# A change to a kernel

A Trainium2 kernel in raw Bass. Each change is traced through the code before it is run; then its result is given, and at the end why.

## The inputs

From the reference program:

~~~python
kernel_name = 'mk_seq_postln_d1_jaxref_r4_3dbb13'
~~~

The reference program's inputs, by name, type and shape:

~~~text
L0_attn_u: float32 [2, 2048, 256]
L0_attn_in_proj_w: float32 [256, 1288]
L0_attn_conv_weight: float32 [768, 1, 4]
L0_attn_conv_bias: float32 [768]
L0_attn_dt_bias: float32 [8]
L0_attn_A_log: float32 [8]
L0_attn_D_param: float32 [8]
L0_attn_norm_weight: float32 [512]
L0_attn_out_proj_w: float32 [512, 256]
L0_ffn_Wr: float32 [256, 8]
L0_ffn_W1: float32 [8, 256, 1024]
L0_ffn_b1: float32 [8, 1024]
L0_ffn_W2: float32 [8, 1024, 256]
L0_ffn_b2: float32 [8, 256]
~~~

## The kernel

This version passes the check below. Parts that the changes do not touch are left out, as marked.

~~~python
from contextlib import ExitStack
import numpy as np
import concourse.bass as bass
from concourse import mybir
ALU = mybir.AluOpType
ACT = mybir.ActivationFunctionType
AX = mybir.AxisListType.X
F32 = mybir.dt.float32
I32 = mybir.dt.int32
P = 128
NB, L, D = 2, 2048, 256
DI, NS, NH, HD = 512, 128, 8, 64
TAPS = 4
NPROJ = 2 * DI + 2 * NS + NH
XT_TILES = (DI + 2 * NS) // P
XD_TILES = DI // P
NE, FF = 8, 1024
EPS = 1e-5
T = NB * L
NC = T // P
BLOCKS = T // P + NE
LATE = 3
KD, KF, KI = D // P, FF // P, DI // P
M_ID, M_LE, M_GT, M_LT = range(4)
N_MASKS = 4
CW = N_MASKS * P + BLOCKS + NE + NC + P
FILLS = 7
CONV = (TAPS - 1) * XT_TILES
SP_STEPS = 20
TABLES = 2
ROUTE_ONEHOT = 8
def constants():
    k, m = np.arange(P)[:, None], np.arange(P)[None, :]
    masks = [k == m, k <= m, k > m, k < m]
    c, rest = np.zeros((P, CW), np.float32), N_MASKS * P
    for n, mask in enumerate(masks):
        c[:, n * P:(n + 1) * P] = mask
    c[:, rest:rest + BLOCKS] = np.arange(BLOCKS)
    c[:, rest + BLOCKS:rest + BLOCKS + NE] = NE - np.arange(NE)
    chunk = np.arange(NC)
    c[:, rest + BLOCKS + NE:CW - P] = (chunk % NB) * L + (chunk // NB) * P + k + 1
    c[:, CW - P:] = np.arange(P)
    return c
def wait(eng, sem, n):
    if not isinstance(n, int) or n > 0:
        eng.wait_ge(sem, n)
def settled(eng, turns):
    eng.sem_inc(turns, 1)
def edge(eng, sem, c, n):
    if isinstance(c, int):
        wait(eng, sem, n)
def on(c):
    return not isinstance(c, int) or 0 <= c < NC
def mamba_steps(eng, step, first):
    peeled, lag = 8, 6
    for t in range(first, peeled):
        step(t, t % 2)
    with eng.Fori(peeled // 2, NC // 2 - 1) as j:
        for par in range(2):
            step(2 * j + par, par)
    for t in range(NC - 2, NC + lag):
        step(t, t % 2)
def pre_steps(eng, pair_step):
    for pair in range(4):
        pair_step(pair, pair)
    with eng.Fori(1, NC // 8) as q:
        for r in range(4):
            pair_step(4 * q + r, r)
def block_steps(eng, step, first, last, before=None):
    for i in range(first, 8):
        step(i, i % 4, None)
    with eng.Fori(2, BLOCKS // 4 - 1) as j:
        held = before(j) if before else None
        for r in range(4):
            step(4 * j + r, r, held)
    for i in range(BLOCKS - 4, last):
        step(i, i % 4, None)
def build(nc, u, in_proj_w, conv_w, conv_b, dt_bias, a_log, d_param, norm_w, out_proj_w,
          wr, w1, b1, w2, b2, consts, out):
    x1_rows = nc.dram_tensor("x1_rows", [T + 1, D], F32, kind="Internal").ap()
    ctx = ExitStack()
    with ctx:
        wsize = KD * FF + KF * D
        wtotal = NE * wsize
        arena = ctx.enter_context(nc.sbuf_tensor("arena", [P, 53100], F32))
        at = [0]
        def carve(*shape):
            n = int(np.prod(shape))
            v = arena[:, at[0]:at[0] + n]
            at[0] += n
            if len(shape) == 2:
                v = v.rearrange("p (a b) -> p a b", a=shape[0])
            elif len(shape) == 3:
                v = v.rearrange("p (a b c) -> p a b c", a=shape[0], b=shape[1])
            return v
# ... lines 96 to 100 left out
        ident = masks[:, M_ID, :]
# ... lines 102 to 106 left out
        half_neg = carve(2)
        logits = carve(NC, NE)
        wr_sb = carve(KD, NE)
# ... lines 110 to 138 left out
        GT = 4
# ... lines 140 to 145 left out
        w_in = carve(KD, NPROJ)
        w_out = carve(KI, D)
# ... lines 148 to 159 left out
        uT = [carve(KD, P) for _ in range(2)]
        u_res = [carve(D) for _ in range(2)]
        xs = [carve(XT_TILES, P) for _ in range(2)]
        zs = [carve(DI) for _ in range(2)]
        xdt = [carve(NH, HD) for _ in range(2)]
        state = [carve(NH, HD) for _ in range(2)]
        sdec = [carve(NH, HD) for _ in range(2)]
        y = [carve(NH, HD) for _ in range(2)]
        yT = carve(KI, P)
        x1T = carve(KD, P)
        cbm = [carve(P) for _ in range(2)]
        b_sb = [carve(P) for _ in range(2)]
        ssq = carve(2)
        rms = carve(2)
        bst = [carve(6) for _ in range(2)]
        mv = [carve(2) for _ in range(2)]
# ... lines 176 to 181 left out
        xdd = [carve(NH, HD) for _ in range(2)]
# ... lines 183 to 185 left out
        em = [carve(NH, P) for _ in range(2)]
        junk = carve(DI)
        touch = carve(1)
# ... lines 189 to 199 left out
        bank = [ctx.enter_context(nc.psum_tensor(f"bank{n}", [P, 512], F32)) for n in range(8)]
        def sem(name):
            return ctx.enter_context(nc.semaphore(name))
# ... lines 203 to 209 left out
        s_pool_turns, s_dve_turns, s_sp_turns = sem("pool_turns"), sem("dve_turns"), sem("sp_turns")
# ... lines 211 to 222 left out
        s_ures = [sem(f"u_res_loaded{n}") for n in range(2)]
        s_x1st = [sem(f"x1_stored{n}") for n in range(2)]
        q_table = sem("table_touched")
        q_ut, q_ute = sem("u_and_x1_transposed"), sem("uT_and_x1T_ready")
        q_inx, q_xbe, q_tap, q_halo = sem("xbc_product"), sem("xbc_ready"), sem("last_tap_ready"), sem("halo_copied")
        q_conv, q_silx = sem("conv_steps"), sem("xs_ready")
        q_inz, q_silz = sem("z_product"), sem("zs_ready")
        q_xt, q_xte = sem("x_transposed"), sem("x_ready")
        q_bc, q_be, q_cbm = sem("b_and_cb"), sem("b_ready"), sem("cb_masked")
        q_ub, q_seg, q_exp, q_m = sem("a_mask_ready"), sem("segment_sums"), sem("decay_ready"), sem("m_ready")
        q_xdt, q_xdd, q_xd = sem("xdt_ready"), sem("xdd_ready"), sem("xD_ready")
        q_y, q_yv, q_sq = sem("y_products"), sem("y_steps"), sem("y_squared")
        q_st, q_sd, q_s = sem("state_product"), sem("state_decayed"), sem("state_updated")
        q_rms, q_yt, q_yte = sem("rms_steps"), sem("y_transposed"), sem("yT_ready")
        q_op, q_r, q_rstd, q_x1 = sem("out_product"), sem("residual_steps"), sem("rstd_steps"), sem("x1_ready")
        q_lg, q_lge = sem("logit_product"), sem("logits_ready")
# ... lines 239 to 247 left out
        def chunk_rows(c, par):
            return (c - par) * (P // 2) + par * L
        def heads(all_chunks, c, n=HD):
            return (all_chunks[:, bass.ds(c, 1), :].rearrange("p o h -> p (o h)").unsqueeze(2)
                    .broadcast_to([P, NH, n]))
        block = ctx.enter_context(nc.Block())
        @block.sync
        def _(sp):
            sp.dma_start(w_in[:, :, :], in_proj_w.rearrange("(k p) n -> p k n", p=P)).then_inc(s_param, 16)
            sp.dma_start(cst, consts).then_inc(s_const, 16)
            sp.dma_start(dtb_row, dt_bias.partition_broadcast(P)).then_inc(s_param, 16)
            sp.dma_start(negA, a_log.partition_broadcast(P)).then_inc(s_param, 16)
            def load_pair(pair, r):
                wait(sp, s_pre_t, pair - 3)
                sp.dma_start(pre_u[r], u[:, bass.ds(pair * P, P), :].rearrange("b p d -> p b d")).then_inc(s_pre_u[r], 16)
            pre_steps(sp, load_pair)
            sp.dma_start(w_out[:, :, :], out_proj_w.rearrange("(k p) n -> p k n", p=P)).then_inc(s_param2, 16)
            sp.dma_start(nw_col, norm_w).then_inc(s_param2, 16)
            sp.dma_start(cw_sb[:, :, :], conv_w).then_inc(s_param2, 16)
            sp.dma_start(cb_sb, conv_b).then_inc(s_param2, 16)
            sp.dma_start(d_row, d_param.partition_broadcast(P)).then_inc(s_param2, 16)
            sp.dma_start(wr_sb[:, :, :], wr.rearrange("(k p) e -> p k e", p=P)).then_inc(s_param2, 16)
            sp.wait_ge(s_fill, 1)
            sp.dma_start(x1_rows[T:T + 1, :], zrow[0:1, :]).then_inc(s_zrow, 16)
            def step(t, par):
                if on(t - 5):
                    wait(sp, q_x1, t - 4)
                    settled(sp, s_sp_turns)
                    sp.dma_start(x1_rows[bass.ds(chunk_rows(t - 5, 1 - par), P), :], u_res[1 - par]
                                 ).then_inc(s_x1st[1 - par], 16)
                if on(t + 2):
                    wait(sp, q_ut, t + 1)
                    c = t + 2
                    sp.dma_start(u_in[par], u[par, bass.ds((c - par) * (P // 2), P), :]).then_inc(s_uin[par], 16)
                c, p = t - 3, 1 - par
                if on(c):
                    if not isinstance(t, int) or t >= 5:
                        wait(sp, q_ut, t + 2)
                    wait(sp, s_x1st[p], 8 * (c - 2 - p) + 16)
                    settled(sp, s_sp_turns)
                    sp.dma_start(u_res[p], u[p, bass.ds((c - p) * (P // 2), P), :]).then_inc(s_ures[p], 16)
            mamba_steps(sp, step, -2)
            sp.wait_ge(q_lge, NC)
            sp.wait_ge(q_s, NC)
            sp.wait_ge(q_x1, NC)
            sp.wait_ge(q_sq, NC)
# ... lines 294 to 301 left out
        def _(pool):
            pool.memset(zrow, 0.0).then_inc(s_fill, 1)
            pool.memset(ones, 1.0).then_inc(s_fill, 1)
            pool.memset(half_neg, -0.5).then_inc(s_fill, 1)
            pool.memset(state[0][:, :, :], 0.0).then_inc(s_fill, 1)
            pool.memset(state[1][:, :, :], 0.0).then_inc(s_fill, 1)
            for par in range(2):
                pool.memset(xbc[par][:, :, 0:TAPS - 1], 0.0).then_inc(s_fill, 1)
# ... lines 310 to 314 left out
            def step(t, par):
                c, p = t - 1, 1 - par
                if on(c):
                    wait(pool, q_xte, c + 1)
                    wait(pool, q_st, c - 1)
                    pool.tensor_tensor(xdd[p], x_sb[p], heads(dd_all, c), ALU.mult).then_inc(q_xdd, 1)
                    wait(pool, q_yv, 4 * (c - 1))
                    pool.tensor_tensor(xD[p], x_sb[p], d_row.unsqueeze(2).broadcast_to([P, NH, HD]),
                                       ALU.mult).then_inc(q_xd, 1)
                c, p = t, par
                if on(c):
                    wait(pool, q_seg, c - 1)
                    pool.tensor_tensor(ub[p], heads(a_all, c, P), masks[:, M_LE, :].unsqueeze(1)
                                       .broadcast_to([P, NH, P]), ALU.mult).then_inc(q_ub, 1)
                c, p = t - 2, par
                if on(c):
                    wait(pool, q_s, c - 1)
                    pool.tensor_tensor(sdec[p], state[p], heads(cd_all, c), ALU.mult).then_inc(q_sd, 1)
                c, p = t - 3, 1 - par
                if on(c):
                    wait(pool, q_sq, c + 1)
                    wait(pool, q_r, 3 * (c - 2) + 1)
                    settled(pool, s_pool_turns)
                    pool.tensor_scalar(rms[:, p:p + 1], ssq[:, p:p + 1], 1.0 / DI, EPS, ALU.mult, ALU.add
                                       ).then_inc(q_rms, 1)
                    wait(pool, q_rms, 2 * c + 1)
                    pool.tensor_tensor(rms[:, p:p + 1], rms[:, p:p + 1], half_neg[:, 0:1], ALU.pow).then_inc(q_rms, 1)
                c, p = t - 4, par
                if on(c):
                    wait(pool, q_r, 3 * c + 3)
                    wait(pool, q_x1, c - 1)
                    settled(pool, s_pool_turns)
                    pool.tensor_scalar(rstd[:, p:p + 1], mv[p][:, 1:2], EPS, None, ALU.add).then_inc(q_rstd, 1)
                    wait(pool, q_rstd, 2 * c + 1)
                    pool.tensor_tensor(rstd[:, p:p + 1], rstd[:, p:p + 1], half_neg[:, 0:1], ALU.pow
                                       ).then_inc(q_rstd, 1)
            mamba_steps(pool, step, 0)
            pool.wait_ge(s_route, 1)
# ... lines 353 to 356 left out
            def bstep(i, r, held):
                ok = lambda k: not isinstance(k, int) or 0 <= k < BLOCKS
                if ok(i + 2):
                    c, q = i + 2, (r + 2) % 4
                    wait(pool, g_y, c - 3)
                    pool.tensor_copy(idx_col[q], idx_i[:, bass.ds(c, 1)]).then_inc(g_idx, 1)
                    wait(pool, g_idx, c + 1)
                    settled(pool, s_pool_turns)
# ... lines 365 to 367 left out
                if ok(i - 1):
# ... lines 369 to 372 left out
                    settled(pool, s_pool_turns)
                    pool.tensor_scalar(rstd2[p][:, 0:1], mv2[p][:, 1:2], EPS, None, ALU.add).then_inc(g_rs, 1)
                    wait(pool, g_rs, 2 * c + 1)
                    pool.tensor_tensor(rstd2[p][:, 1:2], rstd2[p][:, 0:1], half_neg[:, 0:1], ALU.pow
                                       ).then_inc(g_rs, 1)
                if ok(i - 2):
                    c, q = i - 2, (r - 2) % 4
                    wait(pool, g_out[q], 4 * (c - q))
                    pool.tensor_copy(idx_out[q], idx_i[:, bass.ds(c, 1)]).then_inc(g_oidx, 1)
                    wait(pool, g_oidx, c + 1)
                    wait(pool, g_y, c + 1)
# ... lines 384 to 390 left out
        def _(pe):
            pe.wait_ge(s_const, 16)
            pe.wait_ge(s_param, 48)
            def pre_pair(pair, r):
# ... lines 395 to 397 left out
                for b in range(NB):
                    for k in range(KD):
                        mm = pe.transpose(bank[p][:, (b * KD + k) * P:(b * KD + k + 1) * P],
                                          pre_u[r][:, b, k * P:(k + 1) * P], ident)
                mm.then_inc(s_pre_t, 1)
                pe.wait_ge(s_pre_ev, pair + 1)
                for b in range(NB):
                    for k in range(KD):
                        mm = pe.matmul(bank[2][:, bass.ds(pair * (NB * NH) + b * NH, NH)],
                                       pre_uT[p][:, b * KD + k, :], w_in[:, k, NPROJ - NH:NPROJ],
                                       start=(k == 0), stop=(k == KD - 1))
                mm.then_inc(s_pre_dt, 1)
            pre_steps(pe, pre_pair)
            pe.wait_ge(s_sp, SP_STEPS)
            flat = lambda v: v.rearrange("p c h -> p (c h)")
            pe.wait_ge(s_fill, FILLS)
            pe.matmul(bank[3][:, 0:NC * NH], masks[:, M_LE, :], flat(a_all), start=True, stop=True)
            pe.matmul(bank[4][:, 0:NC * NH], masks[:, M_GT, :], flat(a_all), start=True, stop=True)
            pe.matmul(bank[5][:, 0:NC * NH], ones, flat(a_all), start=True, stop=True).then_inc(s_sums, 1)
            pe.wait_ge(s_pre, 1)
            pe.wait_ge(s_sumx, 3)
            pe.wait_ge(s_param2, 96)
            pe.wait_ge(s_wout, 1)
            def turn(c, behind):
                return min(c + behind, NC) if isinstance(c, int) else c + behind
            def step(t, par):
                c, p = t - 1, 1 - par
                if on(c):
                    wait(pe, q_yte, c - 2)
                    edge(pe, q_silz, c, c)
                    for k in range(KD):
                        mm = pe.matmul(bank[2][:, :], uT[p][:, k, :], w_in[:, k, 0:DI], start=(k == 0), stop=(k == KD - 1))
                    mm.then_inc(q_inz, 1)
                c, p = t, par
                if on(c):
                    wait(pe, q_ute, c + 1)
                    wait(pe, q_tap, c)
                    for m in range(XT_TILES):
                        lo = DI + m * P
                        for k in range(KD):
                            mm = pe.matmul(bank[m // 3][:, (m % 3) * P:(m % 3 + 1) * P], w_in[:, k, lo:lo + P],
                                           uT[p][:, k, :], start=(k == 0), stop=(k == KD - 1))
                    mm.then_inc(q_inx, 1)
                c, p = t - 1, 1 - par
                if on(c):
                    wait(pe, q_ub, c + 1)
                    wait(pe, q_yv, 4 * (c - 2) + 2)
                    edge(pe, q_exp, c, c)
                    for n in range(2):
                        mm = pe.matmul(bank[5 + n][:, :], masks[:, M_GT, :],
                                       ub[p][:, 4 * n:4 * n + 4, :].rearrange("p h l -> p (h l)"), start=True, stop=True)
                    mm.then_inc(q_seg, 1)
                    wait(pe, q_silx, c + 1)
                    wait(pe, q_s, c - 1)
                    edge(pe, q_xte, c, c)
                    for m in range(XD_TILES):
                        mm = pe.transpose(bank[4][:, m * P:(m + 1) * P], xs[p][:, m, :], ident)
                    mm.then_inc(q_xt, 1)
                    wait(pe, q_lge, c - 5)
                    edge(pe, q_be, c, c)
                    edge(pe, q_cbm, c, c)
                    pe.transpose(bank[7][:, 0:P], xs[p][:, XD_TILES, :], ident)
                    pe.matmul(bank[7][:, P:2 * P], xs[p][:, XD_TILES, :], xs[p][:, XD_TILES + 1, :],
                              start=True, stop=True).then_inc(q_bc, 1)
                c, p = t - 4, par
                if on(c):
                    wait(pe, q_yte, c + 1)
                    wait(pe, q_r, 3 * (c - 1) + 1)
                    for k in range(KI):
                        mm = pe.matmul(bank[3][:, 0:D], yT[:, k, :], w_out[:, k, :], start=(k == 0), stop=(k == KI - 1))
                    mm.then_inc(q_op, 1)
                c, p = t - 3, 1 - par
                if on(c):
                    wait(pe, q_yv, 4 * c + 4)
                    wait(pe, q_silz, turn(c, 3))
                    edge(pe, q_yte, c, c)
                    yf = y[p].rearrange("p h d -> p (h d)")
                    for k in range(KI):
                        mm = pe.transpose(bank[2][:, k * P:(k + 1) * P], yf[:, k * P:(k + 1) * P], ident)
                    mm.then_inc(q_yt, 1)
                c, p = t - 2, par
                if on(c):
                    wait(pe, q_m, c + 1)
                    wait(pe, q_xdt, c + 1)
                    wait(pe, q_exp, turn(c, 2))
                    edge(pe, q_yv, c, 4 * (c - 1) + 2)
                    for h in range(NH):
                        pe.matmul(bank[5][:, h * HD:(h + 1) * HD], em[p][:, h, :], xdt[p][:, h, :], start=True, stop=True)
                    wait(pe, q_s, c - 1)
                    pe.matmul(bank[6][:, :], xs[p][:, XD_TILES + 1, :], state[p].rearrange("p h d -> p (h d)"),
                              start=True, stop=True).then_inc(q_y, 1)
                    wait(pe, q_xdd, c + 1)
                    wait(pe, q_be, c + 1)
                    wait(pe, q_xte, turn(c, 2))
                    edge(pe, q_s, c, c)
                    pe.matmul(bank[4][:, :], b_sb[p], xdd[p].rearrange("p h d -> p (h d)"),
                              start=True, stop=True).then_inc(q_st, 1)
                c, p = t - 6, par
                if on(c):
                    wait(pe, q_ute, t + 1)
                    wait(pe, q_be, turn(c, 6))
                    wait(pe, q_cbm, turn(c, 6))
                    edge(pe, q_lge, c, c)
                    for k in range(KD):
                        mm = pe.matmul(bank[7][:, 0:NE], x1T[:, k, :], wr_sb[:, k, :], start=(k == 0), stop=(k == KD - 1))
                    mm.then_inc(q_lg, 1)
                if on(t + 1) or on(t - 5):
                    edge(pe, q_ute, t, t + 1)
                    if on(t):
                        wait(pe, q_tap, t + 1)
                    if on(t + 1):
                        wait(pe, s_uin[1 - par], 8 * (t + par) + 16)
                        for k in range(KD):
                            mm = pe.transpose(bank[0][:, k * P:(k + 1) * P], u_in[1 - par][:, k * P:(k + 1) * P], ident)
                    if on(t - 5):
                        wait(pe, q_x1, t - 4)
                        for k in range(KD):
                            mm = pe.transpose(bank[0][:, D + k * P:D + (k + 1) * P], u_res[1 - par][:, k * P:(k + 1) * P],
                                              ident)
                    mm.then_inc(q_ut, 1)
            mamba_steps(pe, step, -1)
            pe.wait_ge(s_rv, ROUTE_ONEHOT)
            pe.wait_ge(q_lge, NC)
            pe.matmul(bank[0][:, 0:NC * NE], masks[:, M_LT, :], flat(onehot), start=True, stop=True)
            pe.matmul(bank[1][:, 0:NC * NE], ones, flat(onehot), start=True, stop=True).then_inc(s_rp, 1)
            for c in range(NC):
                if c % GT == 0:
                    pe.wait_ge(s_ohs, 3 * (c // GT + 1))
                mm = pe.matmul(bank[2][:, 0:2 * BLOCKS], oh_slot[:, c % GT, :], oh_blk[:, :, c % GT, :],
                               start=(c == 0), stop=(c == NC - 1))
                if c % GT == GT - 1:
                    mm.then_inc(s_inv, 1)
            pe.wait_ge(s_route, 1)
            pe.wait_ge(s_early, 32 * (NE - LATE))
            pe.wait_ge(s_late, 32 * LATE + 32)
            def experts(j):
                return [pe.value_load(eb_i[0:1, bass.ds(4 * j + r, 1)], min_val=0, max_val=NE - 1)
                        for r in range(-1, 4)]
            def bstep(i, r, held):
                ok = lambda k: not isinstance(k, int) or 0 <= k < BLOCKS
                def expert(k, n):
                    if held is not None:
                        return held[n + 1]
                    return pe.value_load(eb_i[0:1, k:k + 1], min_val=0, max_val=NE - 1)
                if ok(i + 1):
# ... lines 543 to 545 left out
                    for k in range(KD):
                        mm = pe.transpose(bank[0][:, k * P:(k + 1) * P], xg[q][:, k * P:(k + 1) * P], ident)
                    mm.then_inc(g_xt, 1)
                if ok(i - 1):
# ... lines 550 to 552 left out
                    for k in range(KF):
                        mm = pe.transpose(bank[3 + k // 4][:, (k % 4) * P:(k % 4 + 1) * P],
                                          h_sb[p][:, k * P:(k + 1) * P], ident)
                    mm.then_inc(g_ht, 1)
                if ok(i):
# ... lines 558 to 561 left out
                    for n in range(2):
                        for k in range(KD):
                            mm = pe.matmul(bank[(1, 6)[p] + n][:, :], xgT[p][:, k, :],
                                           w1_sb[:, bass.ds(e, 1), k, n * 512:(n + 1) * 512]
                                           .rearrange("p o f -> p (o f)"), start=(k == 0), stop=(k == KD - 1))
                        mm.then_inc(g_w1, 1)
                if ok(i - 1):
# ... lines 569 to 572 left out
                    for k in range(KF):
                        mm = pe.matmul(bank[5][:, 0:D], hT[:, k, :], w2_sb[:, bass.ds(e, 1), k, :]
                                       .rearrange("p o d -> p (o d)"), start=(k == 0), stop=(k == KF - 1))
                    mm.then_inc(g_w2, 1)
            block_steps(pe, bstep, -1, BLOCKS + 1, experts)
        @block.scalar
        def _(act):
            act.wait_ge(s_param, 48)
            act.activation(negA, negA, ACT.Exp).then_inc(s_negA, 1)
            def pre_pair(pair, r):
                act.wait_ge(s_pre_t, pair + 1)
                wait(act, s_pre_dt, pair - 1)
                act.copy(pre_uT[r % 2].rearrange("p k t -> p (k t)"), bank[r % 2][:, :]).then_inc(s_pre_ev, 1)
            pre_steps(act, pre_pair)
            for e in range(NE - LATE):
                act.dma_start(w1_sb[:, e, :, :], w1[e].rearrange("(k p) f -> p k f", p=P)).then_inc(s_early, 16)
                act.dma_start(w2_sb[:, e, :, :], w2[e].rearrange("(k p) d -> p k d", p=P)).then_inc(s_early, 16)
            act.wait_ge(s_sp, 2)
            act.activation(dta, dta, ACT.Exp, scale=-1.0).then_inc(s_spx, 1)
            act.wait_ge(s_sums, 1)
            flat = lambda v: v.rearrange("p c h -> p (c h)")
            act.activation(flat(e_all), bank[3][:, 0:NC * NH], ACT.Exp).then_inc(s_sumx, 1)
            act.activation(flat(dd_all), bank[4][:, 0:NC * NH], ACT.Exp).then_inc(s_sumx, 1)
            act.activation(flat(cd_all), bank[5][:, 0:NC * NH], ACT.Exp).then_inc(s_sumx, 1)
            act.wait_ge(s_pre, 1)
            act.wait_ge(s_fill, FILLS)
            def step(t, par):
                c, p = t - 1, 1 - par
                if on(c):
                    wait(act, q_inz, c + 1)
                    wait(act, q_yv, 4 * (c - 1))
                    act.activation(zs[p], bank[2][:, :], ACT.Silu).then_inc(q_silz, 1)
                if on(t):
                    wait(act, q_table, TABLES * t)
                    act.activation(touch, half_neg[:, 0:1], ACT.Exp).then_inc(q_table, 1)
                c, p = t, par
                if on(c):
                    wait(act, q_inx, c + 1)
                    wait(act, q_halo, c - 1)
                    for n in range(2):
                        act.copy(xbc[p][:, 3 * n:3 * n + 3, TAPS - 1:], bank[n][:, 0:3 * P]
                                 .rearrange("p (m t) -> p m t", m=3)).then_inc(q_xbe, 1)
                    wait(act, q_silx, c - 1)
                    for m in range(XT_TILES):
                        mm = act.activation(cv[p][:, m, :], bank[m // 3][:, (m % 3) * P:(m % 3 + 1) * P], ACT.Identity,
                                            bias=cb_sb[:, m:m + 1], scale=cw_sb[:, m, TAPS - 1:TAPS])
                    mm.then_inc(q_tap, 1)
                c, p = t - 1, 1 - par
                if on(c):
                    wait(act, q_seg, c + 1)
                    wait(act, q_y, c - 1)
                    for n in range(2):
                        mm = act.activation(em[p][:, 4 * n:4 * n + 4, :].rearrange("p h l -> p (h l)"), bank[5 + n][:, :],
                                            ACT.Exp)
                    mm.then_inc(q_exp, 1)
                c, p = t - 1, 1 - par
                if on(c):
                    wait(act, q_xt, c + 1)
                    wait(act, q_xdt, c - 1)
                    wait(act, q_xd, c - 1)
                    act.copy(x_sb[p].rearrange("p h d -> p (h d)"), bank[4][:, :]).then_inc(q_xte, 1)
                    wait(act, q_bc, c + 1)
                    wait(act, q_st, c - 1)
                    wait(act, q_cbm, c + 1)
                    act.copy(b_sb[p], bank[7][:, 0:P]).then_inc(q_be, 1)
                c, p = t - 3, 1 - par
                if on(c):
                    wait(act, q_yt, c + 1)
                    wait(act, q_op, c)
                    act.copy(yT.rearrange("p k t -> p (k t)"), bank[2][:, :]).then_inc(q_yte, 1)
                c, p = t - 3, 1 - par
                if on(c):
                    wait(act, q_yv, 4 * c + 4)
                    wait(act, q_rms, 2 * (c - 1))
                    wait(act, q_sq, c)
                    act.activation(junk, y[p].rearrange("p h d -> p (h d)"), ACT.Square,
                                   accum_out=ssq[:, p:p + 1]).then_inc(q_sq, 1)
                if on(t):
                    wait(act, q_table, TABLES * t + 1)
                    act.activation(touch, half_neg[:, 0:1], ACT.Silu).then_inc(q_table, 1)
                if on(t + 1) or on(t - 5):
                    wait(act, q_ut, t + 2)
                    if on(t - 5):
                        wait(act, q_lg, t - 5)
                        mm = act.copy(x1T.rearrange("p k t -> p (k t)"), bank[0][:, D:2 * D])
                    if on(t + 1):
                        mm = act.copy(uT[1 - par].rearrange("p k t -> p (k t)"), bank[0][:, 0:D])
                    mm.then_inc(q_ute, 1)
                c, p = t, par
                if on(c):
                    wait(act, q_conv, CONV * c + CONV)
                    wait(act, q_y, c - 1)
                    act.activation(xs[p], cv[p], ACT.Silu).then_inc(q_silx, 1)
            mamba_steps(act, step, -1)
            act.wait_ge(s_rv, 2)
            act.activation(ex, lt, ACT.Exp).then_inc(s_rx, 1)
            act.wait_ge(s_route, 1)
            def bstep(i, r, held):
                ok = lambda k: not isinstance(k, int) or 0 <= k < BLOCKS
                if ok(i + 1):
                    c, p = i + 1, (r + 1) % 2
                    wait(act, g_xt, c + 1)
                    wait(act, g_w1, 2 * (c - 1))
                    act.copy(xgT[p].rearrange("p k t -> p (k t)"), bank[0][:, 0:D]).then_inc(g_xte, 1)
                if ok(i - 1):
                    c, p = i - 1, (r - 1) % 2
                    wait(act, g_ht, c + 1)
                    wait(act, g_w2, c)
                    for n in range(2):
                        act.copy(hT[:, 4 * n:4 * n + 4, :].rearrange("p k t -> p (k t)"), bank[3 + n][:, :]).then_inc(g_hte, 1)
                if ok(i):
                    c, p = i, r % 2
# ... lines 685 to 691 left out
        def _(dve):
            dve.wait_ge(s_pre_dt, NC // 2)
            n = [0]
            def sp_step(ins):
                n[0] += 1
                ins.then_inc(s_sp, 1)
                dve.wait_ge(s_sp, n[0])
# ... lines 699 to 718 left out
            dve.wait_ge(s_param2, 96)
            for k in range(KI):
                mm = dve.tensor_scalar(w_out[:, k, :], w_out[:, k, :], nw_col[:, k:k + 1], None, ALU.mult)
            mm.then_inc(s_wout, 1)
            dve.wait_ge(s_sumx, 3)
            dve.wait_ge(s_pre, 1)
            dve.wait_ge(s_fill, FILLS)
            def step(t, par):
                c, p = t - 1, 1 - par
                if on(c):
                    wait(dve, q_bc, c + 1)
                    dve.tensor_tensor(cbm[p], bank[7][:, P:2 * P], masks[:, M_LE, :], ALU.mult).then_inc(q_cbm, 1)
                c, p = t, par
                if on(c):
                    wait(dve, q_tap, c + 1)
                    for k in range(TAPS - 1):
                        for m in range(XT_TILES):
# ... lines 736 to 738 left out
                            dve.scalar_tensor_tensor(out=cv[p][:, m, :], in0=src, scalar=cw_sb[:, m, k:k + 1],
                                                     in1=cv[p][:, m, :], op0=ALU.mult, op1=ALU.add).then_inc(q_conv, 1)
                    wait(dve, q_conv, CONV * c + CONV)
                    dve.tensor_copy(xbc[p][:, :, 0:TAPS - 1], xbc[p][:, :, P:P + TAPS - 1]).then_inc(q_halo, 1)
                c, p = t - 1, 1 - par
                if on(c):
                    wait(dve, q_xte, c + 1)
                    wait(dve, q_y, c - 1)
                    dve.tensor_tensor(xdt[p], x_sb[p], heads(dt_all, c), ALU.mult).then_inc(q_xdt, 1)
                    wait(dve, q_exp, c + 1)
                    wait(dve, q_cbm, c + 1)
                    dve.tensor_tensor(em[p], em[p], cbm[p].unsqueeze(1).broadcast_to([P, NH, P]),
                                      ALU.mult).then_inc(q_m, 1)
                c, p = t - 4, par
                if on(c):
                    wait(dve, q_op, c + 1)
                    wait(dve, q_rms, 2 * c + 2)
                    wait(dve, s_ures[p], 8 * (c - p) + 16)
                    dve.scalar_tensor_tensor(out=u_res[p], in0=bank[3][:, 0:D], scalar=rms[:, p:p + 1], in1=u_res[p],
                                             op0=ALU.mult, op1=ALU.add).then_inc(q_r, 1)
                    wait(dve, q_r, 3 * c + 1)
                    dve.bn_stats(bst[p], u_res[p]).then_inc(q_r, 1)
                    wait(dve, q_r, 3 * c + 2)
                    wait(dve, q_rstd, 2 * (c - 1))
                    settled(dve, s_dve_turns)
                    dve.bn_aggr(mv[p], bst[p]).then_inc(q_r, 1)
                c, p = t - 2, par
                if on(c):
                    wait(dve, q_y, c + 1)
                    wait(dve, q_yt, c - 1)
                    wait(dve, q_sq, c - 1)
                    dve.tensor_tensor(y[p], bank[6][:, :].rearrange("p (h d) -> p h d", h=NH), heads(e_all, c),
                                      ALU.mult).then_inc(q_yv, 1)
                    wait(dve, q_yv, 4 * c + 1)
                    dve.tensor_tensor(y[p], bank[5][:, :].rearrange("p (h d) -> p h d", h=NH), y[p],
                                      ALU.add).then_inc(q_yv, 1)
                    wait(dve, q_yv, 4 * c + 2)
                    wait(dve, q_xd, c + 1)
                    dve.tensor_tensor(y[p], y[p], xD[p], ALU.add).then_inc(q_yv, 1)
                    wait(dve, q_yv, 4 * c + 3)
                    wait(dve, q_silz, c + 1)
                    dve.tensor_tensor(y[p].rearrange("p h d -> p (h d)"), y[p].rearrange("p h d -> p (h d)"), zs[p],
                                      ALU.mult).then_inc(q_yv, 1)
                    wait(dve, q_st, c + 1)
                    wait(dve, q_sd, c + 1)
                    dve.tensor_tensor(state[p], bank[4][:, :].rearrange("p (h d) -> p h d", h=NH), sdec[p],
                                      ALU.add).then_inc(q_s, 1)
                c, p = t - 6, par
                if on(c):
                    wait(dve, q_lg, c + 1)
                    dve.tensor_copy(logits[:, bass.ds(c, 1), :].rearrange("p o e -> p (o e)"), bank[7][:, 0:NE]
                                    ).then_inc(q_lge, 1)
                c, p = t - 4, par
                if on(c):
                    wait(dve, q_rstd, 2 * c + 2)
                    dve.tensor_scalar(u_res[p], u_res[p], mv[p][:, 0:1], rstd[:, p:p + 1], ALU.subtract,
                                      ALU.mult).then_inc(q_x1, 1)
            mamba_steps(dve, step, 0)
            dve.wait_ge(q_lge, NC)
            dve.wait_ge(q_x1, NC)
            r = [0]
            def rv(ins):
                r[0] += 1
                ins.then_inc(s_rv, 1)
                dve.wait_ge(s_rv, r[0])
            over_e = lambda v: v.unsqueeze(2).broadcast_to([P, NC, NE])
            mx, sm, prob, ms, pos, slot, blk, blk_id, tmp = (small[:, k, :] for k in range(9))
            tmp_i, slot_i, blk_i = (small[:, k, :].bitcast(I32) for k in range(9, 12))
            rv(dve.tensor_reduce(mx, logits, AX, ALU.max))
            rv(dve.tensor_tensor(lt, logits, over_e(mx), ALU.subtract))
            dve.wait_ge(s_rx, 1)
            rv(dve.tensor_reduce(sm, ex, AX, ALU.add))
            rv(dve.tensor_reduce(mx, ex, AX, ALU.max))
            rv(dve.tensor_tensor(lt, ex, over_e(mx), ALU.is_equal))
# ... lines 813 to 821 left out
            while d < NC:
                rv(dve.tensor_copy(pref[1 - a][:, 0:d, :], pref[a][:, 0:d, :]))
                rv(dve.tensor_tensor(pref[1 - a][:, d:, :], pref[a][:, d:, :], pref[a][:, :NC - d, :], ALU.add))
                a, d = 1 - a, 2 * d
            blocks_i, blocks, end0, end1, start = (tiny[:, k, :] for k in range(5))
            rv(dve.tensor_scalar(blocks, pref[a][:, NC - 1, :], float(P - 1), None, ALU.add))
            rv(dve.tensor_copy(blocks_i.bitcast(I32), blocks))
            rv(dve.tensor_scalar(blocks_i.bitcast(I32), blocks_i.bitcast(I32), 7, None, ALU.logical_shift_right))
# ... lines 830 to 881 left out
            def experts(j):
                return [dve.value_load(eb_i[0:1, bass.ds(4 * j + r, 1)], min_val=0, max_val=NE - 1)
                        for r in range(-1, 4)]
            def bstep(i, r, held):
                ok = lambda k: not isinstance(k, int) or 0 <= k < BLOCKS
                def expert(k, n):
                    if held is not None:
                        return held[n + 1]
                    return dve.value_load(eb_i[0:1, k:k + 1], min_val=0, max_val=NE - 1)
                if ok(i):
                    c, p = i, r % 2
                    e = expert(c, r)
                    for n in range(2):
                        wait(dve, g_w1, 2 * c + n + 1)
                        wait(dve, g_h, 2 * (c - 1))
                        dve.tensor_tensor(hp[p][:, n * 512:(n + 1) * 512], bank[(1, 6)[p] + n][:, :],
                                          b1_rep[:, bass.ds(e, 1), n * 512:(n + 1) * 512].rearrange("p o f -> p (o f)"),
                                          ALU.add).then_inc(g_hb, 1)
                if ok(i - 1):
                    c, q, p = i - 1, (r - 1) % 4, (r - 1) % 2
# ... lines 902 to 904 left out
                    dve.tensor_tensor(yo[q], bank[5][:, 0:D], b2_rep[:, bass.ds(e, 1), :].rearrange("p o d -> p (o d)"),
                                      ALU.add).then_inc(g_r, 1)
                    wait(dve, g_r, 4 * c + 1)
                    dve.scalar_tensor_tensor(out=yo[q], in0=yo[q], scalar=prob_blk[:, bass.ds(c, 1)], in1=xg[q],
                                             op0=ALU.mult, op1=ALU.add).then_inc(g_r, 1)
                    wait(dve, g_r, 4 * c + 2)
                    dve.bn_stats(st2[p], yo[q]).then_inc(g_r, 1)
                    wait(dve, g_r, 4 * c + 3)
                    wait(dve, g_rs, 2 * (c - 1))
                    settled(dve, s_dve_turns)
                    dve.bn_aggr(mv2[p], st2[p]).then_inc(g_r, 1)
                if ok(i - 1):
                    c, q, p = i - 1, (r - 1) % 4, (r - 1) % 2
# ... lines 918 to 921 left out
_INS = ["L0_attn_u", "L0_attn_in_proj_w", "L0_attn_conv_weight", "L0_attn_conv_bias", "L0_attn_dt_bias",
        "L0_attn_A_log", "L0_attn_D_param", "L0_attn_norm_weight", "L0_attn_out_proj_w",
        "L0_ffn_Wr", "L0_ffn_W1", "L0_ffn_b1", "L0_ffn_W2", "L0_ffn_b2"]
def kernel(**inputs):
# ... lines 926 to 930 left out
    for name in _INS:
# ... lines 932 to 938 left out
        args.append(nc.dram_tensor(f"in_{name}", a.shape, mybir.dt.from_np(a.dtype), kind="ExternalInput").ap())
    arrays["in_constants"] = constants()
    args.append(nc.dram_tensor("in_constants", (P, CW), F32, kind="ExternalInput").ap())
    out = nc.dram_tensor("out", (T, D), F32, kind="ExternalOutput").ap()
# ... lines 943 to 946 left out
~~~

## The check

Each version is built for the chip and then run in the instruction-level simulator with its race detector on. The run must end, and the outputs must be finite and agree with the reference within bounds. A version can fail by a data race, a semaphore race, a deadlock, NaN or inf, wrong values, a read of memory that it has not written, or a refusal by the build. The simulator fills memory that was never written with NaN and refuses most reads of bytes that still belong to an earlier tile.

## Change 1, to the kernel above

~~~diff
--- before.py
+++ after.py
@@ -27,7 +27,6 @@
 FILLS = 7
 CONV = (TAPS - 1) * XT_TILES
 SP_STEPS = 20
-TABLES = 2
 ROUTE_ONEHOT = 8
 def constants():
     k, m = np.arange(P)[:, None], np.arange(P)[None, :]
@@ -421,13 +420,6 @@
             def turn(c, behind):
                 return min(c + behind, NC) if isinstance(c, int) else c + behind
             def step(t, par):
-                c, p = t - 1, 1 - par
-                if on(c):
-                    wait(pe, q_yte, c - 2)
-                    edge(pe, q_silz, c, c)
-                    for k in range(KD):
-                        mm = pe.matmul(bank[2][:, :], uT[p][:, k, :], w_in[:, k, 0:DI], start=(k == 0), stop=(k == KD - 1))
-                    mm.then_inc(q_inz, 1)
                 c, p = t, par
                 if on(c):
                     wait(pe, q_ute, c + 1)
@@ -453,54 +445,16 @@
                     for m in range(XD_TILES):
                         mm = pe.transpose(bank[4][:, m * P:(m + 1) * P], xs[p][:, m, :], ident)
                     mm.then_inc(q_xt, 1)
-                    wait(pe, q_lge, c - 5)
-                    edge(pe, q_be, c, c)
-                    edge(pe, q_cbm, c, c)
+                    wait(pe, q_be, c)
+                    wait(pe, q_cbm, c)
                     pe.transpose(bank[7][:, 0:P], xs[p][:, XD_TILES, :], ident)
                     pe.matmul(bank[7][:, P:2 * P], xs[p][:, XD_TILES, :], xs[p][:, XD_TILES + 1, :],
                               start=True, stop=True).then_inc(q_bc, 1)
-                c, p = t - 4, par
-                if on(c):
-                    wait(pe, q_yte, c + 1)
-                    wait(pe, q_r, 3 * (c - 1) + 1)
-                    for k in range(KI):
-                        mm = pe.matmul(bank[3][:, 0:D], yT[:, k, :], w_out[:, k, :], start=(k == 0), stop=(k == KI - 1))
-                    mm.then_inc(q_op, 1)
-                c, p = t - 3, 1 - par
-                if on(c):
-                    wait(pe, q_yv, 4 * c + 4)
-                    wait(pe, q_silz, turn(c, 3))
-                    edge(pe, q_yte, c, c)
-                    yf = y[p].rearrange("p h d -> p (h d)")
-                    for k in range(KI):
-                        mm = pe.transpose(bank[2][:, k * P:(k + 1) * P], yf[:, k * P:(k + 1) * P], ident)
-                    mm.then_inc(q_yt, 1)
-                c, p = t - 2, par
-                if on(c):
-                    wait(pe, q_m, c + 1)
-                    wait(pe, q_xdt, c + 1)
-                    wait(pe, q_exp, turn(c, 2))
-                    edge(pe, q_yv, c, 4 * (c - 1) + 2)
-                    for h in range(NH):
-                        pe.matmul(bank[5][:, h * HD:(h + 1) * HD], em[p][:, h, :], xdt[p][:, h, :], start=True, stop=True)
-                    wait(pe, q_s, c - 1)
-                    pe.matmul(bank[6][:, :], xs[p][:, XD_TILES + 1, :], state[p].rearrange("p h d -> p (h d)"),
-                              start=True, stop=True).then_inc(q_y, 1)
-                    wait(pe, q_xdd, c + 1)
-                    wait(pe, q_be, c + 1)
-                    wait(pe, q_xte, turn(c, 2))
-                    edge(pe, q_s, c, c)
-                    pe.matmul(bank[4][:, :], b_sb[p], xdd[p].rearrange("p h d -> p (h d)"),
-                              start=True, stop=True).then_inc(q_st, 1)
-                c, p = t - 6, par
-                if on(c):
-                    wait(pe, q_ute, t + 1)
-                    wait(pe, q_be, turn(c, 6))
-                    wait(pe, q_cbm, turn(c, 6))
-                    edge(pe, q_lge, c, c)
+                    wait(pe, q_yte, c - 2)
+                    edge(pe, q_silz, c, c)
                     for k in range(KD):
-                        mm = pe.matmul(bank[7][:, 0:NE], x1T[:, k, :], wr_sb[:, k, :], start=(k == 0), stop=(k == KD - 1))
-                    mm.then_inc(q_lg, 1)
+                        mm = pe.matmul(bank[2][:, :], uT[p][:, k, :], w_in[:, k, 0:DI], start=(k == 0), stop=(k == KD - 1))
+                    mm.then_inc(q_inz, 1)
                 if on(t + 1) or on(t - 5):
                     edge(pe, q_ute, t, t + 1)
                     if on(t):
@@ -515,6 +469,51 @@
                             mm = pe.transpose(bank[0][:, D + k * P:D + (k + 1) * P], u_res[1 - par][:, k * P:(k + 1) * P],
                                               ident)
                     mm.then_inc(q_ut, 1)
+                c, p = t - 4, par
+                if on(c):
+                    wait(pe, q_yte, c + 1)
+                    wait(pe, q_r, 3 * (c - 1) + 1)
+                    wait(pe, q_lge, c - 2)
+                    for k in range(KI):
+                        mm = pe.matmul(bank[3][:, 0:D], yT[:, k, :], w_out[:, k, :], start=(k == 0), stop=(k == KI - 1))
+                    mm.then_inc(q_op, 1)
+                c, p = t - 6, par
+                if on(c):
+                    wait(pe, q_ute, t + 1)
+                    edge(pe, q_lge, c, c)
+                    if isinstance(t, int):
+                        wait(pe, q_r, 3 * min(t - 5, NC - 1) + 1)
+                    for k in range(KD):
+                        mm = pe.matmul(bank[3][:, D:D + NE], x1T[:, k, :], wr_sb[:, k, :], start=(k == 0), stop=(k == KD - 1))
+                    mm.then_inc(q_lg, 1)
+                c, p = t - 2, par
+                if on(c):
+                    wait(pe, q_m, c + 1)
+                    wait(pe, q_xdt, c + 1)
+                    wait(pe, q_exp, turn(c, 2))
+                    edge(pe, q_yv, c, 4 * (c - 1) + 2)
+                    for h in range(NH):
+                        pe.matmul(bank[5][:, h * HD:(h + 1) * HD], em[p][:, h, :], xdt[p][:, h, :], start=True, stop=True)
+                    wait(pe, q_s, c - 1)
+                    pe.matmul(bank[6][:, :], xs[p][:, XD_TILES + 1, :], state[p].rearrange("p h d -> p (h d)"),
+                              start=True, stop=True).then_inc(q_y, 1)
+                c, p = t - 3, 1 - par
+                if on(c):
+                    wait(pe, q_yv, 4 * c + 4)
+                    wait(pe, q_silz, turn(c, 3))
+                    edge(pe, q_yte, c, c)
+                    yf = y[p].rearrange("p h d -> p (h d)")
+                    for k in range(KI):
+                        mm = pe.transpose(bank[2][:, k * P:(k + 1) * P], yf[:, k * P:(k + 1) * P], ident)
+                    mm.then_inc(q_yt, 1)
+                c, p = t - 2, par
+                if on(c):
+                    wait(pe, q_xdd, c + 1)
+                    wait(pe, q_be, c + 1)
+                    wait(pe, q_xte, turn(c, 2))
+                    edge(pe, q_s, c, c)
+                    pe.matmul(bank[4][:, :], b_sb[p], xdd[p].rearrange("p h d -> p (h d)"),
+                              start=True, stop=True).then_inc(q_st, 1)
             mamba_steps(pe, step, -1)
             pe.wait_ge(s_rv, ROUTE_ONEHOT)
             pe.wait_ge(q_lge, NC)
@@ -597,13 +596,8 @@
             act.wait_ge(s_pre, 1)
             act.wait_ge(s_fill, FILLS)
             def step(t, par):
-                c, p = t - 1, 1 - par
-                if on(c):
-                    wait(act, q_inz, c + 1)
-                    wait(act, q_yv, 4 * (c - 1))
-                    act.activation(zs[p], bank[2][:, :], ACT.Silu).then_inc(q_silz, 1)
                 if on(t):
-                    wait(act, q_table, TABLES * t)
+                    wait(act, q_table, t)
                     act.activation(touch, half_neg[:, 0:1], ACT.Exp).then_inc(q_table, 1)
                 c, p = t, par
                 if on(c):
@@ -635,11 +629,11 @@
                     wait(act, q_st, c - 1)
                     wait(act, q_cbm, c + 1)
                     act.copy(b_sb[p], bank[7][:, 0:P]).then_inc(q_be, 1)
-                c, p = t - 3, 1 - par
-                if on(c):
-                    wait(act, q_yt, c + 1)
-                    wait(act, q_op, c)
-                    act.copy(yT.rearrange("p k t -> p (k t)"), bank[2][:, :]).then_inc(q_yte, 1)
+                c, p = t - 1, 1 - par
+                if on(c):
+                    wait(act, q_inz, c + 1)
+                    wait(act, q_yv, 4 * (c - 1))
+                    act.activation(zs[p], bank[2][:, :], ACT.Silu).then_inc(q_silz, 1)
                 c, p = t - 3, 1 - par
                 if on(c):
                     wait(act, q_yv, 4 * c + 4)
@@ -647,9 +641,6 @@
                     wait(act, q_sq, c)
                     act.activation(junk, y[p].rearrange("p h d -> p (h d)"), ACT.Square,
                                    accum_out=ssq[:, p:p + 1]).then_inc(q_sq, 1)
-                if on(t):
-                    wait(act, q_table, TABLES * t + 1)
-                    act.activation(touch, half_neg[:, 0:1], ACT.Silu).then_inc(q_table, 1)
                 if on(t + 1) or on(t - 5):
                     wait(act, q_ut, t + 2)
                     if on(t - 5):
@@ -658,6 +649,11 @@
                     if on(t + 1):
                         mm = act.copy(uT[1 - par].rearrange("p k t -> p (k t)"), bank[0][:, 0:D])
                     mm.then_inc(q_ute, 1)
+                c, p = t - 3, 1 - par
+                if on(c):
+                    wait(act, q_yt, c + 1)
+                    wait(act, q_op, c)
+                    act.copy(yT.rearrange("p k t -> p (k t)"), bank[2][:, :]).then_inc(q_yte, 1)
                 c, p = t, par
                 if on(c):
                     wait(act, q_conv, CONV * c + CONV)
@@ -749,19 +745,6 @@
                     wait(dve, q_cbm, c + 1)
                     dve.tensor_tensor(em[p], em[p], cbm[p].unsqueeze(1).broadcast_to([P, NH, P]),
                                       ALU.mult).then_inc(q_m, 1)
-                c, p = t - 4, par
-                if on(c):
-                    wait(dve, q_op, c + 1)
-                    wait(dve, q_rms, 2 * c + 2)
-                    wait(dve, s_ures[p], 8 * (c - p) + 16)
-                    dve.scalar_tensor_tensor(out=u_res[p], in0=bank[3][:, 0:D], scalar=rms[:, p:p + 1], in1=u_res[p],
-                                             op0=ALU.mult, op1=ALU.add).then_inc(q_r, 1)
-                    wait(dve, q_r, 3 * c + 1)
-                    dve.bn_stats(bst[p], u_res[p]).then_inc(q_r, 1)
-                    wait(dve, q_r, 3 * c + 2)
-                    wait(dve, q_rstd, 2 * (c - 1))
-                    settled(dve, s_dve_turns)
-                    dve.bn_aggr(mv[p], bst[p]).then_inc(q_r, 1)
                 c, p = t - 2, par
                 if on(c):
                     wait(dve, q_y, c + 1)
@@ -783,13 +766,27 @@
                     wait(dve, q_sd, c + 1)
                     dve.tensor_tensor(state[p], bank[4][:, :].rearrange("p (h d) -> p h d", h=NH), sdec[p],
                                       ALU.add).then_inc(q_s, 1)
+                c, p = t - 4, par
+                if on(c):
+                    wait(dve, q_op, c + 1)
+                    wait(dve, q_lg, c - 1)
+                    wait(dve, q_rms, 2 * c + 2)
+                    wait(dve, s_ures[p], 8 * (c - p) + 16)
+                    dve.scalar_tensor_tensor(out=u_res[p], in0=bank[3][:, 0:D], scalar=rms[:, p:p + 1], in1=u_res[p],
+                                             op0=ALU.mult, op1=ALU.add).then_inc(q_r, 1)
                 c, p = t - 6, par
                 if on(c):
                     wait(dve, q_lg, c + 1)
-                    dve.tensor_copy(logits[:, bass.ds(c, 1), :].rearrange("p o e -> p (o e)"), bank[7][:, 0:NE]
+                    dve.tensor_copy(logits[:, bass.ds(c, 1), :].rearrange("p o e -> p (o e)"), bank[3][:, D:D + NE]
                                     ).then_inc(q_lge, 1)
                 c, p = t - 4, par
                 if on(c):
+                    wait(dve, q_r, 3 * c + 1)
+                    dve.bn_stats(bst[p], u_res[p]).then_inc(q_r, 1)
+                    wait(dve, q_r, 3 * c + 2)
+                    wait(dve, q_rstd, 2 * (c - 1))
+                    settled(dve, s_dve_turns)
+                    dve.bn_aggr(mv[p], bst[p]).then_inc(q_r, 1)
                     wait(dve, q_rstd, 2 * c + 2)
                     dve.tensor_scalar(u_res[p], u_res[p], mv[p][:, 0:1], rstd[:, p:p + 1], ALU.subtract,
                                       ALU.mult).then_inc(q_x1, 1)
~~~

### Trace

1. Hunks in order.
- `TABLES` is deleted.
- PE: the z matmul (bank 2, `q_inz`) leaves the top of `step`.
- PE: bank 7 writes take `wait` on `q_be`, `q_cbm` and drop `q_lge`; the z matmul follows `q_bc`.
- PE, after the `q_ut` block: out product (new `q_lge` wait), logits into `bank[3][:, D:D + NE]`, y products, y transpose, state product.
- ACT: Silu of z moves after the `b_sb` copy; one table touch per step; the `yT` copy moves after `q_ute`.
- DVE: the residual moves after the state update and gains `wait(dve, q_lg, c - 1)`; the logits copy reads bank 3; `bn_stats` and `bn_aggr` move after it.

New PE order in step t: inx(t), seg, xt, bc, inz (all t-1), ut, op(t-4), lg(t-6), y(t-2), yt(t-3), st(t-2).
ACT: table, xbe/tap(t), exp, xte, be, silz (t-1), sq(t-3), ute, yte(t-3), silx(t).
DVE: cbm(t-1), conv(t), xdt, m (t-1), yv x4, s (t-2), r1(t-4), lge(t-6), stats, aggr, x1 (t-4).
NC = 32; t = 8..29 run in the loop, where `edge` and `isinstance` waits are absent.

2. `q_table`. One increment per step, and step t waits for t: the previous write of `touch` is complete. Both uses of `TABLES` are gone.

3. Does step t close without a cycle? The first PE waits: `q_ute >= t+1` is ACT's increment from step t-1 (step -1 gives 1). seg(t-1) waits `q_yv >= 4(t-3)+2`, DVE step t-1, which needs y(t-3) from PE step t-1. xt waits `q_silx >= t` and `q_s >= t-2`, both step t-1. bc waits `q_be`, `q_cbm >= t-1`, step t-1. inz waits `q_yte >= t-3`, which is yte(t-4) in ACT step t-1. All point backwards.
- ut waits `q_tap >= t+1` (ACT early, needs only inx) and `q_x1 >= t-4` (end of DVE step t-1, needing op(t-5), lg(t-7) of PE step t-1).
- op waits `q_yte >= t-3`, `q_r >= 3(t-5)+1`, `q_lge >= t-6`: all step t-1.
- y(t-2) waits `q_exp >= t`: exp(t-1) in ACT step t needs seg(t-1), issued earlier.
- yt(t-3) waits `q_silz >= t`: silz(t-1) stands behind xte and be; be needs `q_cbm >= t`, DVE's first instruction, needing bc. inz is already issued.
- st waits `q_xte >= t`, likewise met.
- ACT ute needs ut and `q_lg >= t-5`. lg(c) makes the count c+1, so t-5 is lg(t-6), issued in PE step t.

4. The last item needs care. `x1T` copy: `wait(act, q_lg, t - 5)` in ACT step t needs lg(t-6) of PE step t. lg(t-6) waits `q_ute >= t+1`, from ACT step t-1. Between ut and lg stands only op(t-4), whose waits are all step t-1. So lg issues without ACT step t's ute. yte(t-3) then needs yt(t-3), needing silz, earlier on ACT. silx(t) needs conv(t), early on DVE. DVE's later waits (`q_y`, `q_st`, `q_op`, `q_lg >= t-5`) need no later ACT or DVE instruction; `q_xd`, `q_sd` come from Pool step t-1 and t, whose waits are xte(t-1), st(t-3), yv of chunk t-3 (DVE step t-1), seg, s(t-4). Pool's rms(t-3) waits `q_r >= 3(t-5)+1`, step t-1; rstd(t-4) waits aggr in DVE step t. No cycle.

5. Edges. At t = 4, r1(0) waits `q_lg >= -1`, skipped; t = 6, r1(2) waits 1 = lg(0). At t = 35, r1(31) waits 30 = lg(29), PE step 35. At t = 36, lg(30) waits `3*min(31,31)+1 = 94` = r1(31), DVE step 35; t = 37 gives 94 again. `q_ute >= 38` at t = 37: increments run t = -1..36, 38 in all. Each count is reachable.

6. Bank 3, the new sharing. The Trainium skill, "PSUM — Partial Sum Buffer", says two engines in one bank and quadrant collide even on disjoint columns, so every pair counts.
- op(t-4) against r1(t-5): `q_r` wait. Against lge(t-7): `wait(pe, q_lge, c - 2)` = t-6 increments, lge(t-7) done.
- lg(t-6) follows op in PE order, behind the same waits. At t = 36 there is no op: `edge` gives `q_lge >= 30` = lge(29), plus 94.
- r1(t-4) against lg(t-6): `wait(dve, q_lg, c - 1)` = t-5.
- lge(t-6) waits lg(t-6); the same page states matmuls complete in program order, so op(t-4) is complete too.
- Flags: op's group ends before lg's `start=True`, which clears bits and not data; columns 0:256 survive for r1. Columns 256:264 are written by lg before lge reads them.
The bank is ordered in both directions.

7. Bank 2. inz(t-1) follows yte(t-4) by `q_yte`, and yte(t-4) comes after silz(t-2) on ACT; yt(t-4) itself waited for silz(t-2). yt(t-3) waits silz(t-1); yte(t-4) was waited by inz in the same step. At t = 33, 34 `edge(pe, q_yte, c, c)` covers it. At t = 2, `edge` on `q_silz >= 1` holds.

8. `uT[1-par]`: inz(t-1) reads it, ACT step t overwrites it with chunk t+1 after `q_ut >= t+2`. inz now sits just before ut on PE, and PE completes in order, so the read is done. At t = 32 no overwrite follows.

9. Bank 0. ut(t) waits tap(t). inx(t+1) waits `q_ute >= t+2`. At t = 32..36 `edge(pe, q_ute, t, t + 1)` guards. Unchanged in effect.

10. Banks 4 to 7. Bank 7 now has writers bc only, guarded by true waits on be and cbm of the previous chunk. y(t-2) in the loop lacks its `q_yv` edge, but seg(t-1) waited `4(t-3)+2` earlier in the step, the same value. st(t-2) needs s(t-3): xt waited `q_s >= t-2`. xt(t-1) against xte(t-2): st(t-3) waited `q_xte >= t-1`.

11. SBUF. `zs[p]` write waits `q_yv >= 4(c-1)`, chunk c-2 finished. `yT` write waits `q_op >= c` = op(t-4). `x1T` is covered in step 4. `xs[p]` by silx(t) waits y(t-2); `b_sb` waits st(t-3). `y[p]` writes wait yt and sq of chunk c-2. `q_r` order stays r1, stats, aggr per chunk, so 3c+1..3c+3 keep their meaning; stats waits 3c+1. `rms[p]` rewrite for c = t-3 waits r1(t-5). SP's `u_res` reload waits the `x1` store, and `q_ut >= t+2` for the transpose. PE's ut read of `u_res[1-par]` waits `q_x1`. Every reader keeps its guard.

12. Semaphore overshoot. op(t-4) waits `q_lge >= t-6`; the next increment needs lg(t-6), after op. DVE's `q_lg` wait at t-5: lg(t-5) sits behind op(t-3), which waits r1(t-4). Each semaphore has one incrementing engine in order. Part of the DVE conv loop is left out and untouched.

13. No fault follows from the printed lines. The riskiest new access is the logits product in bank 3 beside the out product, closed by `wait(dve, q_lg, c - 1)`, `wait(pe, q_lge, c - 2)` and the tail wait on `q_r`. The version is expected to pass.

Verdict before the run: it passes the check (chance of passing: 80 in 100).

### Result

The version passed the check.

## Why change 1 passed

A near version failed with a data race:

~~~text
PsumBankConflict: PSUM bank conflict (core 0): DVE READ(bank3) and the earlier PE WRITE(bank3) both use PSUM bank 3, partitions 0-31, and nothing orders them: the earlier instruction is PE instruction #1585 and engine DVE is only synchronized with PE instructions through #1583.
Prior Instruction I-2201 :  PE Matmult out=[dt.float32@bank3_set+256:[[512, 128], [1, 8]]] in=[dt.float32@arena_set+33882:[[53100, 128], [1, 8]], dt.float32@arena_set+47916:[[53100, 128], [1, 128]]] start_tensor_calc=False stop_tensor_calc=True tile_size=(128, 128) tile_position=(0, 0)  update:S[logit_product]++1
[cut]
~~~

From that version to this one:

~~~diff
--- before.py
+++ after.py
@@ -770,4 +770,5 @@
                 if on(c):
                     wait(dve, q_op, c + 1)
+                    wait(dve, q_lg, c - 1)
                     wait(dve, q_rms, 2 * c + 2)
                     wait(dve, s_ures[p], 8 * (c - p) + 16)
~~~

The tightest place is PSUM bank 3, which now holds both the out product (`bank[3][:, 0:D]`) and the logits product (`bank[3][:, D:D + NE]`). PE issues the logits of chunk t-6 directly after the out product of chunk t-4. At t = 34 and 35, where `on(t - 2)` is false and DVE no longer waits for `q_y` ahead of it, `wait(dve, q_op, c + 1)` orders the residual read only behind the out product, so the logits matmuls could still be writing that bank.

The deciding rule comes from the Trainium skill, "PSUM — Partial Sum Buffer", and the message agrees with it: two engines in one bank and quadrant collide even on disjoint columns.

`wait(dve, q_lg, c - 1)` closes this. With c = t-4 it asks for t-5 increments, the count that the logits of chunk t-6 produce. It is first emitted at t = 6, with value 1.

The near version lacks only that line. Its message names a PE write at offset 256, 8 columns wide, that increments `logit_product`: the last logits matmul, #1585. DVE was synchronized through #1583, two instructions earlier, and KD = 2, so #1583 fits the end of the out product. The reader is cut from the message. The printed code has two DVE readers of bank 3, and the logits copy already stands behind `wait(dve, q_lg, c + 1)`. That leaves the residual `scalar_tensor_tensor`, the instruction that the added wait guards. In the original kernel the logits went to bank 7, so this pair did not exist. A chip run: not run.

The trace in hindsight. Step 6 decided it: it listed the pairs in bank 3 and closed the residual read against the logits write with `wait(dve, q_lg, c - 1)`, the line whose absence the near version reports. Its counts hold on recount: t-5, t-6, 94 = 3·31+1, and 38 increments of `q_ute`.

Step 10 is false in "Bank 7 now has writers bc only": `bank[(1, 6)[p] + n]` in `bstep` writes bank 7 at p = 1, n = 1. That code is unchanged and stands behind `s_route`.

Step 12 is too wide in "Each semaphore has one incrementing engine in order": DMA semaphores such as `s_param` count transfers that need not complete in issue order. The change alters no wait value on them. Step 12 also left the unprinted lines of the DVE conv loop untraced. The pass settles, for the simulator, that steps 3 and 4 overlooked no wait cycle.

To carry over. When a change moves a matmul output into free columns of a PSUM bank that another engine reads, check every reader of that bank against the new write in both directions, the tail steps included. A wait on the reader's own producer does not cover matmuls issued after it.
